# A change to a kernel

A Trainium2 kernel in Tile for eight cores. Each change is traced through the code before it is run; then its result is given, and at the end why.

## The inputs

From the reference program:

~~~python
kernel_name = 'mk_xattn_ffn_d2_seqx_r2_41bdc3'
~~~

The reference program's inputs, by name, type and shape, before any split over the cores:

~~~text
x: bfloat16 [8, 512, 512]
ctx_1024: bfloat16 [8, 512, 512]
L0_xattn_Wq: bfloat16 [512, 512]
L0_xattn_bq: bfloat16 [512]
L0_xattn_Wk: bfloat16 [512, 512]
L0_xattn_bk: bfloat16 [512]
L0_xattn_Wv: bfloat16 [512, 512]
L0_xattn_bv: bfloat16 [512]
L0_xattn_Wo: bfloat16 [512, 512]
L0_xattn_bo: bfloat16 [512]
L0_ffn_Wc: bfloat16 [512, 32, 4]
L0_ffn_bc: bfloat16 [32, 4]
L0_ffn_W1: bfloat16 [32, 4, 512, 32]
L0_ffn_b1: bfloat16 [32, 4, 32]
L0_ffn_W2: bfloat16 [32, 4, 512, 32]
L0_ffn_b2: bfloat16 [32, 4, 512]
L1_xattn_igate_kernel: bfloat16 [1536, 8]
L1_xattn_igate_bias: bfloat16 [8]
L1_xattn_fgate_kernel: bfloat16 [1536, 8]
L1_xattn_fgate_bias: bfloat16 [8]
L1_ffn_W1: bfloat16 [2048, 512]
L1_ffn_b1: bfloat16 [2048]
L1_ffn_W2: bfloat16 [512, 2048]
L1_ffn_b2: bfloat16 [512]
~~~

## The kernel

This version passes the check below.

~~~python
import numpy as np
import concourse.bass as bass
import concourse.tile as tile
from concourse import mybir
from concourse.masks import make_identity
DT = mybir.dt
BF, F32, F16 = DT.bfloat16, DT.float32, DT.float16
A = mybir.ActivationFunctionType
O = mybir.AluOpType
E = mybir.EngineType
X = mybir.AxisListType.X
ALL = ("core_a", "core_b", "hbm")
GROUPS = [list(range(8))]
MAGIC = 12582912.0
HALF = 1536.0
LIMIT = 64.0
TC = 256
NC = 2
def input_shard_spec():
    return {
        "x": (ALL, None, None),
        "ctx_1024": (ALL, None, None),
        "L0_ffn_W1": (ALL, None, None, None),
        "L0_ffn_W2": (ALL, None, None, None),
        "L1_ffn_W1": (ALL, None),
        "L1_ffn_W2": (None, ALL),
    }
def kernel(tc, ins, outs):
    nc = tc.nc
    V, S, P, T_, SY = nc.vector, nc.scalar, nc.gpsimd, nc.tensor, nc.sync
    mmul = T_.matmul
    out = outs[0]
    S.preload_act_table_set("natural_log_exp_and_others")
    from contextlib import ExitStack
    es = ExitStack()
    with es:
        cst = es.enter_context(tc.sbuf_pool(name="cst", bufs=1))
        mm = es.enter_context(tc.tile_pool(name="mm", bufs=8, space=bass.MemoryType.PSUM))
        wk = es.enter_context(tc.sbuf_pool(name="wk", bufs=2))
        one = cst
        def mmt(shape, name, dt=F32):
            return mm.tile(shape, dt, name=name, tag="mm")
        ctx_raw = one.tile([128, 4, 512], BF, name="ctx_raw", tag="q0")
        xr = one.tile([128, 4, 512], BF, name="xr")
        wq = one.tile([128, 4, 512], BF, name="wq", tag="q1")
        wk_ = one.tile([128, 4, 512], BF, name="wk_", tag="q2")
        wv = one.tile([128, 4, 512], BF, name="wv", tag="q3")
        wo = one.tile([128, 4, 512], BF, name="wo")
        def wload(eng, t, w):
            eng.dma_start(out=t[:], in_=w.rearrange("(k p) e -> p k e", p=128))
        w1s = one.tile([128, 2, 512], BF, name="w1s")
        w2s = one.tile([128, 4, 256], BF, name="w2s")
        rows = one.tile([25, 128], BF, name="rows")
        wload(S, ctx_raw, ins["ctx_1024"][0])
        SY.dma_start(out=rows[0:4, :], in_=ins["L0_xattn_bq"][:].rearrange("(k p) -> k p", p=128))
        SY.dma_start(out=rows[4:8, :], in_=ins["L0_xattn_bk"][:].rearrange("(k p) -> k p", p=128))
        SY.dma_start(out=rows[8:24, :], in_=ins["L1_ffn_b1"][:].rearrange("(k p) -> k p", p=128))
        SY.dma_start(out=rows[24:25, :], in_=ins["L0_ffn_bc"][:].rearrange("e s -> (e s)").unsqueeze(0))
        wload(S, wk_, ins["L0_xattn_Wk"][:, :])
        wload(SY, xr, ins["x"][0])
        wload(S, wq, ins["L0_xattn_Wq"][:, :])
        wload(SY, wv, ins["L0_xattn_Wv"][:, :])
        ident = one.tile([128, 128], BF, name="ident")
        make_identity(nc, ident[:])
        def const(name, arr, dt=BF):
            t = one.tile(list(arr.shape), dt, name="c_" + name)
            d = nc.inline_tensor(np.ascontiguousarray(arr, dtype=np.float32), name="k_" + name)
            P.dma_start(out=t[:], in_=d[tuple(slice(None) for _ in arr.shape)])
            return t
        pi = np.arange(128)
        def bcast_row(name, v):
            t = one.tile([128, 512], BF, name=name)
            SY.dma_start(out=t[:], in_=v[:].unsqueeze(0).to_broadcast([128, 512]))
            return t
        bv_b = bcast_row("bv_b", ins["L0_xattn_bv"])
        SY.dma_start(out=w1s[:], in_=ins["L1_ffn_W1"][:].rearrange("(i p) d -> p i d", p=128))
        SY.dma_start(out=w2s[:], in_=ins["L1_ffn_W2"][:].rearrange("(j p) h -> p j h", p=128))
        w1m = one.tile([128, 16, 128], BF, name="w1m", tag="r0")
        w2m = one.tile([128, 16, 128], BF, name="w2m", tag="r1")
        SY.dma_start(out=w2m[:], in_=ins["L0_ffn_W2"][:].rearrange("e s (p j) f -> p (e s) (j f)", j=4))
        SY.dma_start(out=w1m[:], in_=ins["L0_ffn_W1"][:].rearrange("e s (p j) f -> p (e s) (j f)", j=4))
        bo_b = bcast_row("bo_b", ins["L0_xattn_bo"])
        wload(SY, wo, ins["L0_xattn_Wo"][:, :])
        wc = one.tile([128, 4, 128], BF, name="wc")
        SY.dma_start(out=wc[:], in_=ins["L0_ffn_Wc"][:].rearrange("(k p) e s -> p k (e s)", p=128))
        b1m = one.tile([32, 128], BF, name="b1m")
        SY.dma_start(out=b1m[:], in_=ins["L0_ffn_b1"][:].rearrange("e s f -> e (s f)"))
        b2m = one.tile([128, 512], BF, name="b2m")
        SY.dma_start(out=b2m[:], in_=ins["L0_ffn_b2"][:].rearrange("e s d -> (e s) d"))
        gk = one.tile([128, 12, 40], BF, name="gk")
        P.memset(gk[:], 0.0)
        SY.dma_start(out=gk[:, :, 0:8], in_=ins["L1_xattn_igate_kernel"][:].rearrange("(k p) h -> p k h", p=128))
        SY.dma_start(out=gk[:, :, 32:40], in_=ins["L1_xattn_fgate_kernel"][:].rearrange("(k p) h -> p k h", p=128))
        gbi = one.tile([8, 2], BF, name="gbi")
        SY.dma_start(out=gbi[:, 0:1], in_=ins["L1_xattn_igate_bias"][:].unsqueeze(1))
        SY.dma_start(out=gbi[:, 1:2], in_=ins["L1_xattn_fgate_bias"][:].unsqueeze(1))
        b2f_b = bcast_row("b2f_b", ins["L1_ffn_b2"])
        ob32 = const("ob32", (pi[:, None] // 32 == (np.arange(32)[None, :] // 8)))
        identf = const("identf", np.eye(128), F32)
        tie = const("tie", np.broadcast_to(np.linspace(0.0, 1e-6, 32, dtype=np.float32), (128, 32)).copy(), F32)
        blk = np.arange(32)
        selb1 = const("selb1", np.repeat((np.arange(32)[:, None] == blk[None, :]), 32, axis=1).astype(np.float32))
        bmask = const("bmask", (pi[:, None] // 32 == (np.arange(32)[None, :] // 8)))
        ut = np.zeros((128, 1032), np.float32)
        ut[pi, 8 * pi + 8] = 1.0
        utab = const("utab", ut)
        cmask = const("cmask", np.where(pi[:, None] > pi[None, :], -30000.0, 0.0))
        d8 = const("d8", (pi[:, None] % 32 == np.arange(8)[None, :]), F32)
        onesf = one.tile([128, 128], F32, name="onesf")
        V.memset(onesf[:], 1.0)
        ones8 = one.tile([8, 256], F32, name="ones8")
        V.memset(ones8[:], 1.0)
        nln8 = one.tile([128, 1], F32, name="nln8")
        V.memset(nln8[:], -float(np.log(8.0)))
        onesb = one.tile([128, 128], BF, name="onesb")
        V.memset(onesb[:], 1.0)
        onesh = one.tile([128, 1], F16, name="onesh")
        V.memset(onesh[:], 1.0)
        nhalf = one.tile([1, 128], F16, name="nhalf")
        V.memset(nhalf[:], -HALF)
        half = one.tile([128, 1], F32, name="half")
        V.memset(half[:], HALF)
        eps5 = one.tile([128, 1], F32, name="eps5")
        V.memset(eps5[:], 1e-5)
        def cp(e, o, i):
            if e == "v":
                V.tensor_copy(o, i)
            else:
                S.copy(o, i)
        def transp4(dst, src, e):
            ps = mmt([128, 4, 128], "tp", BF)
            for k in range(4):
                T_.transpose(ps[:, k, :], src[:, 128 * k:128 * k + 128], ident[:])
            cp(e, dst, ps[:])
        def layernorm(c, srcs, dst):
            n = len(srcs)
            mv = wk.tile([128, n, 2], F32, name="mv", tag="mv%d" % c, bufs=1)
            for t, s in enumerate(srcs):
                st = wk.tile([128, 6], F32, name="st", tag="st")
                V.bn_stats(st[:], s)
                V.bn_aggr(mv[:, t, :], st[:])
            lv = wk.tile([128, n], F32, name="lv", tag="lv%d" % c, bufs=1)
            rs = wk.tile([128, n], F32, name="rs", tag="rs%d" % c, bufs=1)
            S.activation(lv[:], mv[:, :, 1], A.Ln, bias=eps5[:])
            S.activation(rs[:], lv[:], A.Exp, scale=-0.5)
            for t, s in enumerate(srcs):
                V.tensor_scalar(dst[:, t, :], s, mv[:, t, 0:1], rs[:, t:t + 1], op0=O.subtract, op1=O.mult)
        order = {E.PE, E.DVE, E.Activation}
        ctxT = one.tile([128, 4, 512], BF, name="ctxT")
        cols = one.tile([128, 25], F32, name="cols")
        KT = one.tile([128, 4, 512], BF, name="KT", tag="dc0")
        ksq = one.tile([128, 4, 512], BF, name="ksq", tag="r2")
        kmx = None
        Vaug = one.tile([128, 4, 16, 33], BF, name="Vaug", tag="dc1")
        P.memset(Vaug[:, :, :, 32:33], 1.0)
        def vproj(t):
            ps = mmt([128, 16, 32], "vps")
            for k in range(4):
                mmul(ps[:], lhsT=ctxT[:, k, 128 * t:128 * t + 128], rhs=wv[:, k, :], start=k == 0, stop=k == 3)
            return ps
        def vbias(t, ps):
            V.tensor_tensor(Vaug[:, t, :, 0:32], ps[:], bv_b[:].rearrange("p (h d) -> p h d", d=32), O.add)
        def kproj():
            nonlocal kmx
            for t in range(4):
                transp4(ctxT[:, :, 128 * t:128 * t + 128], ctx_raw[:, t, :], "s")
            colsP = mmt([128, 25], "colsP", BF)
            T_.transpose(colsP[:], rows[:], ident[0:25, 0:25])
            V.tensor_copy(cols[:], colsP[:])
            yield
            for m in range(4):
                ps = mmt([128, 512], "kps")
                for k in range(4):
                    mmul(ps[:], lhsT=wk_[:, k, 128 * m:128 * m + 128], rhs=ctxT[:, k, :], start=k == 0, stop=k == 3)
                S.activation(ksq[:, m, :], ps[:], A.Square, bias=cols[:, 4 + m:5 + m])
                V.tensor_scalar(KT[:, m, :], ps[:], cols[:, 4 + m:5 + m], None, op0=O.add)
                if m % 2:
                    yield
            kmx = normmax(ksq, 512, "kmx")
        scale = 1.0 / float(np.sqrt(32.0))
        def normmax(sq, n, name):
            ps = mmt([128, n], name + "p")
            for hg in range(4):
                mmul(ps[32 * hg:32 * hg + 32, :], lhsT=ob32[:], rhs=sq[:, hg, :], start=True, stop=True, tile_position=(0, 32 * hg))
            m = one.tile([128, 1], F32, name=name)
            V.tensor_reduce(m[:], ps[:], axis=X, op=O.max)
            return m
        QTs, QSs, flags = {}, {}, {}
        def qproj(c):
            xn = wk.tile([128, 2, 512], BF, name="xn", tag="xn%d" % c, bufs=1)
            layernorm(c, [xr[:, 2 * c + t, :] for t in range(2)], xn)
            yield
            xnT = wk.tile([128, 4, TC], BF, name="xnT", tag="xnT%d" % c, bufs=1)
            for t in range(2):
                transp4(xnT[:, :, 128 * t:128 * t + 128], xn[:, t, :], "v")
            yield
            QT = wk.tile([128, 4, TC], BF, name="QT", tag="QT%d" % c, bufs=1)
            qsq = wk.tile([128, 4, TC], BF, name="qsq", tag="xn%d" % c, bufs=1)
            for m in range(4):
                ps = mmt([128, TC], "qps")
                for k in range(4):
                    mmul(ps[:], lhsT=wq[:, k, 128 * m:128 * m + 128], rhs=xnT[:, k, :], start=k == 0, stop=k == 3)
                S.activation(qsq[:, m, :], ps[:], A.Square, bias=cols[:, m:m + 1])
                V.tensor_scalar(QT[:, m, :], ps[:], cols[:, m:m + 1], None, op0=O.add)
            yield
            qmx = normmax(qsq, TC, "qmx%d" % c)
            vp = [vproj(0), vproj(1)] if c == 0 else []
            ind = one.tile([128, 1], BF, name="ind%d" % c)
            V.tensor_scalar(ind[:], qmx[:], kmx[:], (LIMIT / scale) ** 2, op0=O.mult, op1=O.is_gt)
            cnt = mmt([128, 1], "cnt")
            mmul(cnt[:], lhsT=onesb[:], rhs=ind[:], start=True, stop=True)
            sf = one.tile([128, 1], F32, name="sf%d" % c)
            V.tensor_scalar(sf[:], cnt[:], 0.5, None, op0=O.is_lt)
            fl = one.tile([1, 1], DT.int32, name="fl%d" % c)
            V.tensor_scalar(fl[:], cnt[0:1, :], 0.5, None, op0=O.is_gt)
            QS = wk.tile([128, 4, TC], BF, name="QS", tag="xnT%d" % c, bufs=1)
            V.tensor_scalar(QS[:], QT[:], sf[:], None, op0=O.mult)
            QTs[c], QSs[c], flags[c] = QT, QS, fl
            for t, ps in enumerate(vp):
                vbias(t, ps)
        def run(*gens):
            live = [[g, n] for g, n in gens]
            while live:
                for e in list(live):
                    for _ in range(e[1]):
                        if next(e[0], "end") == "end":
                            live.remove(e)
                            break
        xs = one.tile([128, 4, 512], F32, name="xs")
        for t in range(4):
            P.tensor_tensor(xs[:, t, :], xr[:, t, :], bo_b[:], O.add)
        ctxA = one.tile([128, 4, 8, 65], BF, name="ctxA")
        P.memset(ctxA[:, :, :, 64:65], 1.0)
        P.tensor_copy(ctxA[:, :, :, 0:64], ctx_raw[:].rearrange("p t (h d) -> p t h d", d=64))
        Ocs = {}
        def attn(c):
            QS = QSs[c]
            Oc = Ocs[c] = wk.tile([128, 2, 512], BF, name="Oc", tag="Oc%d" % c, bufs=1)
            def values(hg, PT):
                op = mmt([128, 2, 4, 33], "op")
                for t in range(2):
                    for r in range(4):
                        for kt in range(4):
                            mmul(op[:, t, r, :], lhsT=PT[:, r, kt, 128 * t:128 * t + 128],
                                 rhs=Vaug[:, kt, 4 * hg + r, :], start=kt == 0, stop=kt == 3)
                rc = wk.tile([128, 2, 4], F32, name="rc", tag="rc")
                V.reciprocal(rc[:], op[:, :, :, 32])
                V.tensor_tensor(Oc[:, :, 128 * hg:128 * hg + 128].rearrange("p t (r d) -> p t r d", d=32),
                                op[:, :, :, 0:32], rc[:].unsqueeze(3).to_broadcast([128, 2, 4, 32]), O.mult)
            def scores(n):
                hg, kp = n // 2, n % 2
                tl = [mmt([128, 2, TC], "s%d" % r) for r in range(4)]
                for k2 in range(2):
                    kt = 2 * kp + k2
                    for r in range(4):
                        mmul(tl[r][:, k2, :],
                             lhsT=KT[32 * r:32 * r + 32, hg, 128 * kt:128 * kt + 128],
                             rhs=QS[32 * r:32 * r + 32, hg, :], start=True, stop=True)
                return tl
            PTs = {}
            tl = scores(0)
            for n in range(8):
                hg, kp = n // 2, n % 2
                if kp == 0:
                    PTs[hg] = wk.tile([128, 4, 4, TC], BF, name="PT", tag="PT")
                for r in range(4):
                    S.activation(PTs[hg][:, r, 2 * kp:2 * kp + 2, :], tl[r][:], A.Exp, scale=scale)
                if n < 7:
                    tl = scores(n + 1)
                if c == 0 and n < 2:
                    vbias(2 + n, vproj(2 + n))
                if c == 0 and kp == 1:
                    if 0 < hg < 3:
                        load_flag(hg - 1)
                if kp == 0 and hg > 0:
                    values(hg - 1, PTs[hg - 1])
                yield
            values(3, PTs[3])
            yield
        regs = {}
        def load_flag(c):
            regs[c] = nc.values_load(flags[c][0:1, 0:1], min_val=0, max_val=1)
        def exact(c):
            QT, Oc = QTs[c], Ocs[c]
            with tc.If(regs[c] > 0):
                with tc.For_i(0, 4, 1) as hg:
                    for t in range(2):
                        for r in range(4):
                            kh = wk.tile([32, 512], BF, name="kh", tag="q2", bufs=3)
                            V.tensor_copy(kh[:], KT[32 * r:32 * r + 32, bass.ds(hg, 1), :].rearrange("p a b -> p (a b)"))
                            qh = wk.tile([32, 128], BF, name="qh", tag="f1k", bufs=3)
                            V.tensor_copy(qh[:], QT[32 * r:32 * r + 32, bass.ds(hg, 1), 128 * t:128 * t + 128].rearrange("p a b -> p (a b)"))
                            ps = mmt([128, 512], "xs")
                            mmul(ps[:], lhsT=qh[:], rhs=kh[:], start=True, stop=True)
                            nm = wk.tile([128, 2], F32, name="nm", tag="nm")
                            V.tensor_reduce(nm[:, 0:1], ps[:], axis=X, op=O.max)
                            V.tensor_scalar(nm[:, 0:1], nm[:, 0:1], -scale, None, op0=O.mult)
                            pe = wk.tile([128, 512], BF, name="pe", tag="q2", bufs=3)
                            S.activation(pe[:], ps[:], A.Exp, scale=scale, bias=nm[:, 0:1], accum_out=nm[:, 1:2])
                            pet = wk.tile([128, 4, 128], BF, name="pet", tag="q2", bufs=3)
                            transp4(pet[:], pe[:], "v")
                            po = mmt([128, 32], "po")
                            for kt in range(4):
                                mmul(po[:], lhsT=pet[:, kt, :],
                                     rhs=Vaug[:, kt, bass.ds(4 * hg + r, 1), 0:32].rearrange("p a b -> p (a b)"), start=kt == 0, stop=kt == 3)
                            V.reciprocal(nm[:, 1:2], nm[:, 1:2])
                            V.tensor_scalar(Oc[:, t, bass.ds(128 * hg + 32 * r, 32)], po[:], nm[:, 1:2], None, op0=O.mult)
        def oproj(c):
            Oc = Ocs[c]
            OT = wk.tile([128, 4, TC], BF, name="OT", tag="xnT%d" % c, bufs=1)
            for t in range(2):
                transp4(OT[:, :, 128 * t:128 * t + 128], Oc[:, t, :], "v")
            yield
            for t in range(2):
                ps = mmt([128, 512], "ops")
                for k in range(4):
                    mmul(ps[:], lhsT=OT[:, k, 128 * t:128 * t + 128], rhs=wo[:, k, :], start=k == 0, stop=k == 3)
                V.tensor_tensor(xs[:, 2 * c + t, :], ps[:], xs[:, 2 * c + t, :], O.add)
                yield
        def gather(every, mine):
            with tc.collective(replica_groups=GROUPS, shared_outs=[every], sems=1) as cc:
                (recv,) = cc.sems
                cc.remote_dma_broadcast_einops(every, mine, remote_sem=recv, repeat="R p f -> S p R f")
                cc.wait_inc(recv, 16, acquire=[every])
        W = {}
        def prep():
            part = one.tile([128, 2], F32, name="part")
            part_all = one.tile([128, 8, 2], F32, name="part_all")
            V.tensor_reduce(part[:, 0:1], w1s[:].rearrange("p a b -> p (a b)"), axis=X, op=O.add, apply_absolute_value=True)
            V.tensor_reduce(part[:, 1:2], w2s[:].rearrange("p a b -> p (a b)"), axis=X, op=O.add, apply_absolute_value=True)
            gather(part_all[:], part[:])
            yield
            w1a = one.tile([128, 8, 2048], BF, name="w1a", tag="w1a")
            w1o = one.tile([128, 4, 16, 32], BF, name="w1o", tag="r2")
            w2o = one.tile([128, 4, 16, 32], BF, name="w2o", tag="r3")
            P.tensor_copy(w1o[:], w1m[:].rearrange("p e (j f) -> p j e f", j=4))
            P.tensor_copy(w2o[:], w2m[:].rearrange("p e (j f) -> p j e f", j=4))
            gather(w1a[:], w1o[:].rearrange("p j e f -> p (j e f)"))
            yield
            yield
            w2t = one.tile([128, 4, 512], BF, name="w2t", tag="r0")
            for b in range(4):
                ps = mmt([128, 4, 128], "w2p", BF)
                for j in range(4):
                    T_.transpose(ps[:, j, :], w2o[:, j, 4 * b:4 * b + 4, :].rearrange("p e f -> p (e f)"), ident[:])
                V.tensor_copy(w2t[:, b, :].rearrange("p (q j) -> p j q", j=4), ps[:])
            w2a = one.tile([128, 8, 2048], BF, name="w2a", tag="w2a")
            gather(w2a[:], w2t[:].rearrange("p a b -> p (a b)"))
            yield
            psum2 = one.tile([128, 2], F32, name="psum2")
            V.tensor_reduce(psum2[:], part_all[:].rearrange("p r c -> p c r"), axis=X, op=O.add)
            wsp = mmt([128, 2], "wsp")
            mmul(wsp[:], lhsT=onesf[:], rhs=psum2[:], start=True, stop=True)
            ws = one.tile([128, 2], F32, name="ws")
            V.tensor_scalar(ws[:], wsp[:], 1.0 / (2048 * 512), 1e-5, op0=O.mult, op1=O.max)
            nws = one.tile([128, 2], F32, name="nws")
            V.tensor_scalar(nws[:], ws[:], -1.0, None, op0=O.mult)
            iws = one.tile([128, 2], F32, name="iws")
            V.reciprocal(iws[:], ws[:])
            ws127 = one.tile([128, 2], F32, name="ws127")
            V.tensor_scalar(ws127[:], ws[:], 1.0 / 127.0, None, op0=O.mult)
            yield
            def ternary(src, i, name):
                tm = one.tile([128, 1024], F32, name="tern", tag="r1")
                tq = src
                V.tensor_scalar(tq, src, ws[:, i:i + 1], nws[:, i:i + 1], op0=O.min, op1=O.max)
                V.tensor_scalar(tm[:], tq, iws[:, i:i + 1], MAGIC, op0=O.mult, op1=O.add)
                V.tensor_scalar(tq, tm[:], MAGIC, None, op0=O.subtract)
                return tq
            t1 = ternary(w1s[:].rearrange("p a b -> p (a b)"), 0, "t1q")
            yield
            t2 = ternary(w2s[:].rearrange("p a b -> p (a b)"), 1, "t2q")
            yield
            f1t = one.tile([128, 4, 256], BF, name="f1t", tag="r2")
            for i in range(2):
                ps = mmt([128, 4, 128], "f1p", BF)
                for k in range(4):
                    T_.transpose(ps[:, k, :], t1[:, 512 * i + 128 * k:512 * i + 128 * k + 128], ident[:])
                V.tensor_copy(f1t[:, :, 128 * i:128 * i + 128], ps[:])
            yield
            f2t = one.tile([128, 2, 512], F16, name="f2t", tag="r3")
            for i in range(2):
                ps = mmt([128, 4, 128], "f2p", BF)
                for j in range(4):
                    T_.transpose(ps[:, j, :], t2[:, 256 * j + 128 * i:256 * j + 128 * i + 128], ident[:])
                V.tensor_copy(f2t[:, i, :], ps[:].rearrange("p j q -> p (j q)"))
            W.update(w1a=w1a, w2a=w2a, f1t=f1t, f2t=f2t, ws=ws)
        def moe(c):
            xn = wk.tile([128, 2, 512], BF, name="xn2", tag="xn%d" % c, bufs=1)
            layernorm(c, [xs[:, 2 * c + t, :] for t in range(2)], xn)
            yield
            xnT = wk.tile([128, 4, TC], BF, name="xnT2", tag="xnT%d" % c, bufs=1)
            for t in range(2):
                transp4(xnT[:, :, 128 * t:128 * t + 128], xn[:, t, :], "v")
            yield
            lp = mmt([128, 8, 32], "lp")
            for k in range(4):
                mmul(lp[:], lhsT=wc[:, k, :], rhs=xnT[:, k, :], start=k == 0, stop=k == 3)
            L = wk.tile([128, 8, 32], F32, name="L", tag="f1k", bufs=3)
            V.scalar_tensor_tensor(L[:], lp[:], cols[:, 24:25], tie[:].unsqueeze(1).to_broadcast([128, 8, 32]), op0=O.add, op1=O.add)
            mx = wk.tile([128, 8], F32, name="mx", tag="mx%d" % c, bufs=1)
            V.tensor_reduce(mx[:], L[:], axis=X, op=O.max)
            pT = wk.tile([128, TC], BF, name="pT", tag="pT%d" % c, bufs=1)
            V.tensor_tensor(pT[:].rearrange("p (n t) -> p n t", t=32), L[:], mx[:].unsqueeze(2).to_broadcast([128, 8, 32]), O.is_equal)
            yield
            pp = mmt([128, 2, 128], "pp", BF)
            for t in range(2):
                T_.transpose(pp[:, t, :], pT[:, 128 * t:128 * t + 128], ident[:])
            perm = wk.tile([128, 2, 128], BF, name="perm", tag="perm%d" % c, bufs=1)
            V.tensor_copy(perm[:], pp[:])
            yield
            if c:
                yield from after(("moe", 0))
            gT = [one.tile([128, 2, 128, 8], BF, name="gT0", tag="q0"), one.tile([128, 2, 128, 8], BF, name="gT1", tag="q1")]
            for jp in range(2):
                tl = [mmt([128, 512], "g%d" % r) for r in range(4)]
                for j2 in range(2):
                    for t in range(2):
                        for r in range(4):
                            mmul(tl[r][:, (2 * j2 + t) * 128:(2 * j2 + t) * 128 + 128],
                                 lhsT=xn[32 * r:32 * r + 32, t, bass.ds(2 * jp + j2, 128, step=4)],
                                 rhs=perm[32 * r:32 * r + 32, t, :], start=True, stop=True)
                for r in range(4):
                    cp("s" if r == 0 or (c == 1 and r == 2) else "v",
                       gT[jp][:, :, :, bass.ds(r, 2, step=4)].rearrange("p j e t -> p j t e"),
                       tl[r][:].rearrange("p (j t e) -> p j t e", j=2, t=2))
                yield
            w1a, w2a = W["w1a"], W["w2a"]
            inner = wk.tile([128, 32, 32], BF, name="inner", tag="inner", bufs=1)
            for hb in range(2):
                ps = mmt([128, 16, 32], "inp")
                mmul(ps[:], lhsT=b1m[:], rhs=selb1[:, 512 * hb:512 * hb + 512], start=True, stop=False)
                for b16 in range(16):
                    b = 16 * hb + b16
                    w1v = w1a[:, b // 4, :].rearrange("p (j b f) -> p j b f", j=4, b=4)
                    for j in range(4):
                        mmul(ps[:, b16, :], lhsT=w1v[:, j, b % 4, :],
                             rhs=gT[j // 2][:, j % 2, 4 * b:4 * b + 4, :], start=False, stop=j == 3 and b16 == 15)
                V.scalar_tensor_tensor(inner[:, 16 * hb:16 * hb + 16, :], ps[:], 0.0,
                                       bmask[:].unsqueeze(1).to_broadcast([128, 16, 32]), op0=O.max, op1=O.mult)
                yield
            if c:
                ffn_weights()
            PB = one.tile([128, 8, TC], BF, name="PB", tag="q2")
            for g2 in range(4):
                ps = mmt([128, 2, TC], "pbp")
                for g in range(2):
                    for n in range(8):
                        o = 128 * (2 * g2 + g) - n + 8
                        mmul(ps[:, g, 32 * n:32 * n + 32], lhsT=utab[:, o:o + 128],
                             rhs=pT[:, 32 * n:32 * n + 32], start=True, stop=True)
                S.copy(PB[:, 2 * g2:2 * g2 + 2, :], ps[:])
                if g2 % 2:
                    yield
            Ra = [one.tile([128, 4, 512], BF, name="Ra%d" % z, tag="q%d" % z) for z in range(2)]
            for g in range(8):
                ps = mmt([128, 512], "rp")
                for q in range(4):
                    b = 4 * g + q
                    mmul(ps[32 * q:32 * q + 32, :], lhsT=inner[:, b, :],
                         rhs=w2a[:, b // 4, 512 * (b % 4):512 * (b % 4) + 512], start=True, stop=True,
                         tile_position=(0, 32 * q))
                cp("v" if g % 2 else "s", Ra[g // 4][:, g % 4, :], ps[:])
                if g % 2:
                    yield
            for t in range(2):
                yp = mmt([128, 512], "yp")
                mmul(yp[:], lhsT=pT[:, 128 * t:128 * t + 128], rhs=b2m[:], start=True, stop=False)
                for g in range(8):
                    mmul(yp[:], lhsT=PB[:, g, 128 * t:128 * t + 128], rhs=Ra[g // 4][:, g % 4, :], start=False, stop=g == 7)
                V.tensor_tensor(xs[:, 2 * c + t, :], yp[:], xs[:, 2 * c + t, :], O.add)
                yield
        GL = one.tile([128, 512], BF, name="GL")
        P.memset(GL[:], 0.0)
        P.memset(GL[64:72, :], 1.0)
        P.memset(GL[96:104, :], 1.0)
        GB = one.tile([128, TC], BF, name="GB")
        P.memset(GB[:], 0.0)
        P.memset(GB[0:8, :], 1.0)
        P.memset(GB[32:40, :], 1.0)
        gb = one.tile([8, 2], F32, name="gb")
        Fc = one.tile([8, 512], F32, name="Fc")
        Mc = one.tile([8, 512], F32, name="Mc")
        def mlstm(c):
            sl = slice(TC * c, TC * c + TC)
            qn = wk.tile([128, 2, 512], BF, name="qn", tag="xn%d" % c, bufs=1)
            layernorm(c, [xs[:, 2 * c + t, :] for t in range(2)], qn)
            yield
            qT = wk.tile([128, 4, TC], BF, name="qT", tag="xnT%d" % c, bufs=1)
            for t in range(2):
                transp4(qT[:, :, 128 * t:128 * t + 128], qn[:, t, :], "v")
            yield
            gp = mmt([40, TC], "gp")
            for n, k in enumerate((4, 5, 6, 7, 8, 9, 10, 11, 0, 1, 2, 3)):
                mmul(gp[:], lhsT=gk[:, k, :], rhs=qT[:, k, :] if k < 4 else ctxT[:, k % 4, sl], start=n == 0, stop=n == 11)
            if c == 0:
                V.tensor_copy(gb[:], gbi[:])
            def s8(name):
                return wk.tile([8, TC], F32, name=name, tag=name, bufs=1)
            fg, ig, ab, ex = (s8("g_" + q) for q in ("fg", "ig", "ab", "ex"))
            ln, lf, av = ab, ex, fg
            V.tensor_scalar(fg[:], gp[32:40, :], gb[:, 1:2], None, op0=O.add)
            V.tensor_scalar(ig[:], gp[0:8, :], gb[:, 0:1], None, op0=O.add)
            S.activation(ab[:], fg[:], A.Abs)
            S.activation(ex[:], ab[:], A.Exp, scale=-1.0)
            S.activation(ln[:], ex[:], A.Ln, bias=1.0)
            V.scalar_tensor_tensor(lf[:], fg[:], 0.0, ln[:], op0=O.min, op1=O.subtract)
            V.tensor_tensor_scan(Fc[:, sl], ones8[:], lf[:], 0.0 if c == 0 else Fc[:, TC * c - 1:TC * c], op0=O.mult, op1=O.add)
            V.tensor_tensor(av[:], ig[:], Fc[:, sl], O.subtract)
            V.tensor_tensor_scan(Mc[:, sl], av[:], av[:], -1e30 if c == 0 else Mc[:, TC * c - 1:TC * c], op0=O.max, op1=O.max)
            mt = ig
            V.tensor_tensor(mt[:], Fc[:, sl], Mc[:, sl], O.add)
            V.tensor_copy(GL[0:8, sl], av[:])
            V.tensor_tensor(GL[32:40, sl], av[:], GL[0:8, sl], O.subtract)
            nh = wk.tile([8, TC], BF, name="nh", tag="nh", bufs=1)
            V.tensor_scalar(nh[:], Mc[:, sl], -1.0, None, op0=O.mult)
            V.tensor_copy(GB[64:72, :], nh[:])
            V.scalar_tensor_tensor(GB[96:104, :], Mc[:, sl], -1.0, nh[:], op0=O.mult, op1=O.subtract)
            yield
            GR = one.tile([128, 8, TC], BF, name="GR", tag="q3")
            for h in range(8):
                (P if h >= 4 else V).tensor_scalar(GR[:, h, :], GB[:], d8[:, h:h + 1], None, op0=O.mult)
            yield
            mp = mmt([128, 2, 8], "mp")
            for t in range(2):
                T_.transpose(mp[:, t, :], mt[:, 128 * t:128 * t + 128], identf[0:8, 0:8])
            em = wk.tile([128, 2, 8], F32, name="em", tag="em%d" % c, bufs=1)
            V.tensor_scalar(em[:], mp[:], -1.0, 20.0, op0=O.mult, op1=O.min)
            S.activation(em[:], em[:], A.Exp)
            def blocks():
                off = 0
                for J in range(2 * c + 2):
                    i0 = 128 if J == 2 * c + 1 else 0
                    yield J, i0, TC - i0, off
                    off += TC
            yield
            for h2 in range(0, 8, 2):
                Cs = []
                for h in (h2, h2 + 1):
                    pr = slice(64 * (h % 2), 64 * (h % 2) + 64)
                    nb = 1 + c
                    ld = [mmt([128, 512], "ld") for _ in range(nb)]
                    qk = [mmt([128, 512], "qk") for _ in range(nb)]
                    for J, i0, w, off in blocks():
                        b_, o0 = off // 512, off % 512
                        mmul(ld[b_][:, o0:o0 + w], lhsT=GL[:, 128 * J:128 * J + 128], rhs=GR[:, h, i0:i0 + w], start=True, stop=J < 2 * c)
                        if J >= 2 * c:
                            mmul(ld[b_][:, o0:o0 + 128], lhsT=ident[:], rhs=cmask[:], start=False, stop=True)
                        mmul(qk[b_][:, o0:o0 + w], lhsT=ctxT[pr, h // 2, 128 * J:128 * J + 128], rhs=qT[pr, h // 2, i0:i0 + w], start=True, stop=True)
                    DC = one.tile([128, 2, 2, 512], BF, name="DC", tag="dc%d" % (h % 2))
                    D, C = DC[:, 0], DC[:, 1]
                    Cs.append(C)
                    for b_ in range(nb):
                        w = 384 if b_ == nb - 1 else 512
                        S.activation(D[:, b_, 0:w], ld[b_][:, 0:w], A.Exp, bias=nln8[:])
                        V.tensor_tensor(C[:, b_, 0:w], qk[b_][:, 0:w], D[:, b_, 0:w], O.mult)
                    yield
                u = mmt([128, 2, 2, 65], "u")
                for t in range(2):
                    js = [b for b in blocks() if b[0] <= 2 * c + t]
                    for a in range(2):
                        C = Cs[a]
                        for n, (J, i0, w, off) in enumerate(js):
                            bank, o0 = off // 512, off % 512
                            o0 += 128 * t - i0
                            mmul(u[:, t, a, :], lhsT=C[:, bank, o0:o0 + 128], rhs=ctxA[:, J, h2 + a, :], start=n == 0, stop=n == len(js) - 1)
                sq = wk.tile([128, 2, 2, 64], F32, name="sq", tag="f1k", bufs=3)
                S.activation(sq[:], u[:, :, :, 0:64], A.Square)
                ss = wk.tile([128, 2, 2], F32, name="ss", tag="ss")
                V.tensor_reduce(ss[:], sq[:], axis=X, op=O.add)
                n1 = wk.tile([128, 2, 2], F32, name="n1", tag="n1")
                S.activation(n1[:], u[:, :, :, 64], A.Abs)
                V.tensor_tensor(n1[:], n1[:], em[:, :, h2:h2 + 2], O.max)
                V.tensor_scalar(n1[:], n1[:], 1e-6, 1e-3, op0=O.add, op1=O.mult)
                V.tensor_tensor(n1[:], n1[:], n1[:], O.mult)
                V.scalar_tensor_tensor(ss[:], ss[:], 1.0 / 64.0, n1[:], op0=O.mult, op1=O.add)
                S.activation(ss[:], ss[:], A.Ln)
                S.activation(ss[:], ss[:], A.Exp, scale=-0.5)
                hx = wk.tile([128, 2, 2, 64], F32, name="hx", tag="f1k", bufs=3)
                V.tensor_tensor(hx[:], u[:, :, :, 0:64], ss[:].unsqueeze(3).to_broadcast([128, 2, 2, 64]), O.mult)
                xv = xs[:, 2 * c:2 * c + 2, 64 * h2:64 * h2 + 128]
                P.tensor_tensor(xv, xv, hx[:].rearrange("p t h d -> p t (h d)"), O.add)
                yield
        def ffn(c):
            ws = W["ws"]
            sc = wk.tile([128, 2, 4], F32, name="sc", tag="sc%d" % c, bufs=1)
            xq = wk.tile([128, 2, 512], BF, name="xq", tag="xn%d" % c, bufs=1)
            lnf = one.tile([128, 2, 512], F32, name="lnf", tag="q2")
            layernorm(c, [xs[:, 2 * c + t, :] for t in range(2)], lnf)
            for t in range(2):
                xv = lnf[:, t, :]
                V.tensor_reduce(sc[:, t, 0:1], xv, axis=X, op=O.max, apply_absolute_value=True)
                V.tensor_scalar(sc[:, t, 0:1], sc[:, t, 0:1], 1e-5, 1.0 / 127.0, op0=O.max, op1=O.mult)
                V.reciprocal(sc[:, t, 1:2], sc[:, t, 0:1])
                V.tensor_tensor(sc[:, t, 2:3], sc[:, t, 0:1], ws[:, 0:1], O.mult)
                tm = wk.tile([128, 512], F32, name="tq", tag="tq")
                V.tensor_scalar(tm[:], xv, sc[:, t, 1:2], MAGIC, op0=O.mult, op1=O.add)
                V.tensor_scalar(xq[:, t, :], tm[:], MAGIC, sc[:, t, 2:3], op0=O.subtract, op1=O.mult)
                xv = xs[:, 2 * c + t, :]
                P.tensor_tensor(xv, xv, b2f_b[:], O.add)
            f1a, f2a = W["f1a"], W["f2a"]
            yield
            xqT = wk.tile([128, 4, TC], BF, name="xqT", tag="xnT%d" % c, bufs=1)
            for t in range(2):
                transp4(xqT[:, :, 128 * t:128 * t + 128], xq[:, t, :], "v")
            G = [wk.tile([128, 8, TC], F32, name="G%d" % z, tag="PT") for z in range(2)]
            yield
            am = wk.tile([128, 2, TC], F32, name="am", tag="am", bufs=1)
            def gv(h2):
                return G[h2 // 4][:, 2 * (h2 % 4):2 * (h2 % 4) + 2, :]
            for h2 in range(8):
                ps = mmt([128, 2, TC], "hps")
                for i in range(2):
                    for k in range(4):
                        mmul(ps[:, i, :], lhsT=f1a[:, h2, 256 * k + 128 * i:256 * k + 128 * i + 128], rhs=xqT[:, k, :], start=k == 0, stop=k == 3)
                for i in range(2):
                    S.activation(gv(h2)[:, i, :], ps[:, i, :], A.Gelu, bias=cols[:, 8 + 2 * h2 + i:9 + 2 * h2 + i])
                if h2 % 2:
                    z = h2 // 2
                    V.tensor_reduce(am[:, min(z, 1), :], G[z // 2][:, 4 * (z % 2):4 * (z % 2) + 4, :].rearrange("p h t -> p t h"),
                                    axis=X, op=O.max, apply_absolute_value=True)
                    if z:
                        V.tensor_tensor(am[:, 0, :], am[:, 0, :], am[:, 1, :], O.max)
            mp = mmt([128, 2, 128], "amp")
            for t in range(2):
                T_.transpose(mp[:, t, :], am[:, 0, 128 * t:128 * t + 128], identf[:])
            hs = wk.tile([128, 2, 2], F32, name="hs", tag="hs%d" % c, bufs=1)
            V.tensor_reduce(hs[:, :, 0], mp[:], axis=X, op=O.max)
            V.tensor_scalar(hs[:, :, 0], hs[:, :, 0], 1e-5, 1.0 / 127.0, op0=O.max, op1=O.mult)
            V.reciprocal(hs[:, :, 1], hs[:, :, 0])
            rb = mmt([128, 2, 128], "rb")
            for t in range(2):
                dg = wk.tile([128, 128], F32, name="dg", tag="f1k", bufs=3)
                V.tensor_scalar(dg[:], identf[:], hs[:, t, 1:2], None, op0=O.mult)
                mmul(rb[:, t, :], lhsT=onesf[:], rhs=dg[:], start=True, stop=True)
            rbs = wk.tile([128, TC], F32, name="rbs", tag="rbs", bufs=1)
            V.tensor_copy(rbs[:], rb[:].rearrange("p a b -> p (a b)"))
            V.tensor_scalar(hs[:, :, 0], hs[:, :, 0], ws[:, 1:2], None, op0=O.mult)
            yield
            if c == 0:
                cp_ = mmt([1, 512], "cs")
                for k in range(16):
                    mmul(cp_[:], lhsT=onesh[:], rhs=f2a[:, k // 2, 512 * (k % 2):512 * (k % 2) + 512], start=k == 0, stop=k == 15)
                cs = one.tile([1, 512], F16, name="cs")
                V.tensor_copy(cs[:], cp_[:])
                W["cs"] = cs
            Q = [one.tile([128, 8, TC], F16, name="Q%d" % z, tag="q%d" % z) for z in range(2)]
            for h2 in range(8):
                tm = wk.tile([128, 2, TC], F32, name="tg", tag="tq")
                (P if h2 % 3 == 1 else V).tensor_tensor(tm[:], gv(h2), rbs[:].unsqueeze(1).to_broadcast([128, 2, TC]), O.mult)
                S.activation(Q[h2 // 4][:, 2 * (h2 % 4):2 * (h2 % 4) + 2, :], tm[:], A.Identity, bias=half[:])
                if c == 0 and h2 % 4 == 3:
                    yield
            ot = wk.tile([128, 2, 512], BF, name="ot", tag="Oc%d" % c, bufs=1)
            for t in range(2):
                op = mmt([128, 512], "fo")
                for h2 in range(8):
                    for i in range(2):
                        mmul(op[:], lhsT=Q[h2 // 4][:, 2 * (h2 % 4) + i, 128 * t:128 * t + 128], rhs=f2a[:, h2, 512 * i:512 * i + 512],
                             start=h2 == 0 and i == 0, stop=False)
                    if c == 0 and h2 % 4 == 3:
                        yield
                mmul(op[:], lhsT=nhalf[:], rhs=W["cs"][:], start=False, stop=True)
                V.scalar_tensor_tensor(ot[:, t, :], op[:], hs[:, t, 0:1], xs[:, 2 * c + t, :], op0=O.mult, op1=O.add)
                ev = W["eva"][:, 2 * c + t]
                gather(ev, ot[:, t, :])
                for q in range(4):
                    (SY if q % 2 else S).dma_start(
                        out=out[2 * q:2 * q + 2, TC * c + 128 * t:TC * c + 128 * t + 128, :].rearrange("q p d -> p q d"),
                        in_=ev[:, 2 * q:2 * q + 2, :])
            yield
        def ffn_weights():
            fa = one.tile([128, 2, 8, 1024], BF, name="fa", tag="w1a")
            f1a, f2a = fa[:, 0], fa[:, 1].bitcast(F16)
            gather(f1a, W["f1t"][:].rearrange("p a b -> p (a b)"))
            gather(fa[:, 1], W["f2t"][:].bitcast(BF).rearrange("p a b -> p (a b)"))
            W.update(f1a=f1a, f2a=f2a)
        done = set()
        def after(what):
            while what not in done:
                yield
        def chunk(c):
            if c:
                yield from second
            exact(c)
            yield from oproj(c)
            yield from moe(c)
            done.add(("moe", c))
            if c:
                yield from after(("mlstm", 0))
            yield from mlstm(c)
            done.add(("mlstm", c))
            if c == 0:
                yield from after(("moe", 1))
                W["eva"] = one.tile([128, 4, 8, 512], BF, name="eva", tag="w2a")
            yield from ffn(c)
        with tc.manual_schedule(engines=order):
            run((kproj(), 1), (qproj(0), 1))
            first, q1, pr = attn(0), qproj(1), prep()
            next(first)
            next(q1)
            next(pr)
        run((first, 1), (q1, 1), (pr, 1))
        second = attn(1)
        next(second)
        next(second)
        with tc.manual_schedule(engines={E.PE}):
            run((chunk(0), 1), (chunk(1), 1))
~~~

## The check

Each version is built for the chip and then run in the instruction-level simulator with its race detector on. The run must end, and the outputs must be finite and agree with the reference within bounds. A version can fail by a data race, a semaphore race, a deadlock, NaN or inf, wrong values, a read of memory that it has not written, or a refusal by the build. The simulator fills memory that was never written with NaN and refuses most reads of bytes that still belong to an earlier tile. Tile gives a tile its slot at its first write; tiles of one tag take their slots in the order in which the code first writes them, while other ready work may be reordered; a deadlock over slots is found when the kernel is built.

## Change 1, to the kernel above

~~~diff
--- before.py
+++ after.py
@@ -283,6 +283,8 @@
         def exact(c):
             QT, Oc = QTs[c], Ocs[c]
             with tc.If(regs[c] > 0):
+                ps, pb = mmt([128, 512], "xs"), mmt([128, 512], "xb")
+                pt, po = pb[:, 0:256].bitcast(BF).rearrange("p (k q) -> p k q", k=4), pb[:, 256:288]
                 with tc.For_i(0, 4, 1) as hg:
                     for t in range(2):
                         for r in range(4):
@@ -290,7 +292,6 @@
                             V.tensor_copy(kh[:], KT[32 * r:32 * r + 32, bass.ds(hg, 1), :].rearrange("p a b -> p (a b)"))
                             qh = wk.tile([32, 128], BF, name="qh", tag="f1k", bufs=3)
                             V.tensor_copy(qh[:], QT[32 * r:32 * r + 32, bass.ds(hg, 1), 128 * t:128 * t + 128].rearrange("p a b -> p (a b)"))
-                            ps = mmt([128, 512], "xs")
                             mmul(ps[:], lhsT=qh[:], rhs=kh[:], start=True, stop=True)
                             nm = wk.tile([128, 2], F32, name="nm", tag="nm")
                             V.tensor_reduce(nm[:, 0:1], ps[:], axis=X, op=O.max)
@@ -298,13 +299,14 @@
                             pe = wk.tile([128, 512], BF, name="pe", tag="q2", bufs=3)
                             S.activation(pe[:], ps[:], A.Exp, scale=scale, bias=nm[:, 0:1], accum_out=nm[:, 1:2])
                             pet = wk.tile([128, 4, 128], BF, name="pet", tag="q2", bufs=3)
-                            transp4(pet[:], pe[:], "v")
-                            po = mmt([128, 32], "po")
+                            for k in range(4):
+                                T_.transpose(pt[:, k, :], pe[:, 128 * k:128 * k + 128], ident[:])
+                            V.tensor_copy(pet[:], pt)
                             for kt in range(4):
-                                mmul(po[:], lhsT=pet[:, kt, :],
+                                mmul(po, lhsT=pet[:, kt, :],
                                      rhs=Vaug[:, kt, bass.ds(4 * hg + r, 1), 0:32].rearrange("p a b -> p (a b)"), start=kt == 0, stop=kt == 3)
                             V.reciprocal(nm[:, 1:2], nm[:, 1:2])
-                            V.tensor_scalar(Oc[:, t, bass.ds(128 * hg + 32 * r, 32)], po[:], nm[:, 1:2], None, op0=O.mult)
+                            V.tensor_scalar(Oc[:, t, bass.ds(128 * hg + 32 * r, 32)], po, nm[:, 1:2], None, op0=O.mult)
         def oproj(c):
             Oc = Ocs[c]
             OT = wk.tile([128, 4, TC], BF, name="OT", tag="xnT%d" % c, bufs=1)
@@ -704,5 +706,5 @@
         second = attn(1)
         next(second)
         next(second)
-        with tc.manual_schedule(engines={E.PE}):
+        with tc.manual_schedule(engines=order):
             run((chunk(0), 1), (chunk(1), 1))
~~~

### Trace

1. Hunks, in the diff's order.
 - Hunk 1, inside `with tc.If(regs[c] > 0):` and before `For_i`: `ps, pb = mmt([128, 512], "xs"), mmt([128, 512], "xb")`, two tiles of tag `mm` (8 PSUM slots, 2048 bytes a partition each). `pt` is `pb[:, 0:256]` seen as bf16 `[128, 4, 128]`, and `po` is `pb[:, 256:288]` fp32.
 - Hunk 2 removes the per-trip `ps`.
 - Hunk 3 puts the transposes into `pt` and the values product into `po`, both in the bank of `pb`; the `transp4` tile and the old `po` tile go.
 - Hunk 4: the last `manual_schedule` takes `order` = {PE, DVE, Activation} in place of {PE}.

2. Shapes and bytes of the aliases. 256 fp32 are 1024 bytes, which as bf16 are 512 elements; `"p (k q) -> p k q", k=4` gives q=128, so `pt` covers bytes 0 to 1023. `po` covers bytes 1024 to 1151. The sum is below 2048, and the two do not overlap. `bitcast` to a narrower type must multiply the last dimension; the printed code only casts between 2-byte types, so the width change rests on the usual meaning of the call.

3. Operand legality. `T_.transpose(pt[:, k, :], pe[:, ...], ident[:])` writes bf16 from bf16, as `transp4` does with its bf16 tile. The Trainium skill (PSUM page) says that a transpose of 2-byte elements writes pairs as words, and lands each element correctly when runs are even and start on a 4-byte boundary. Each k starts at 256k bytes and has 128 elements, so the condition holds. `V.tensor_copy(pet[:], pt)` has one PSUM input and an SBUF output. The last `tensor_scalar` reads fp32 from `po` with an SBUF pointer scalar. All are legal.

4. Does the shared bank spoil a sum? The order within one (t, r) is four transposes, the copy of `pt`, then four matmuls with `start=kt == 0`. The first matmul clears the bits of the whole bank, not its data. No partial sum is open in `pt`, and `po` sums over kt=0..3 with no transpose between, since PE is in program order and the next transposes come after kt=3. The next trip's transposes clear the bits again, but `po` then restarts at kt=0. Values stay right for r=0, for a middle r=2 and t=1, and for the last r=3.

5. Can DVE read the bank while PE writes it? The matmuls into `po` read `pet`, which the copy from `pt` writes; that dependency puts PE after the read. The next (t, r) transposes against the `tensor_scalar` that reads `po`: different columns, same bank. Tile orders two engines on one bank within one tensor, so the write waits although the bytes differ. `ps`: the matmul of the next r writes what `V.tensor_reduce` and `S.activation` read; both are accesses of the same tile and are ordered. Between hg trips the loop's back edge is a full barrier. No collision follows.

6. First write inside the loop. `ps` is first written at hg=0, t=0, r=0 by the matmul with `start=True`, and `pt` by the transposes before the copy; `po` by kt=0 before its read. No read precedes its write. On hg=1, 2, 3 the same instructions run on the same slots. No other `mm` tile is written inside the loop, so a release at the end of the body cannot hand the bank to another tile before the next trip. How the builder accepts a tile requested outside a `For_i` and first written inside it is not shown in the printed lines; it remains a build risk.

7. Slots at the If for c=0. `second` has run n=0 and n=1, and `tl = scores(2)` leaves four `mm` tiles whose Exp comes in a later step. Four slots remain and the block needs two. For c=1 `second` is exhausted, so its four are gone, and chunk 0 finishes its PSUM tiles in each step at that stage. The `wk` tag `q2` has 3 slots for `kh`, `pe`, `pet`; each next `kh` needs only a tile whose readers came before.

8. Now the order of DVE and ACT. Question: does any tile need a slot whose holder is read later in code order? Then an in-order engine could stop for ever.
 - `mm` while `attn(1)` runs: four `tl` at each yield. `scores(n+1)` follows the Exps of the four before, so 8 slots hold both sets. Chunk 0's steps meanwhile are `oproj` (two `tp`, then `ops`), the layernorm, two more `tp`, `lp`, `pp`; each is consumed in its step.
 - Chunk 1's scores stop at n=6, its fifth step. `moe(0)`'s four `g` tiles come after three oproj yields and four moe yields, later than that; even 4+4 would fit.
 - `PT`, 2 slots: hg=2's tile is written after `values(0)` in code order, and hg=3's after `values(1)`.

9. Tags shared across chunks, later.
 - `gT` and `Ra` (`q0`, `q1`) and `PB` (`q2`) of `moe(1)` wait in code for `("moe", 0)`.
 - `GR` (`q3`), `DC` and `g_fg` to `g_ex`: `mlstm(1)` is held by `after(("mlstm", 0))`. `KT` and `Vaug` (`dc0`, `dc1`) are last read in `exact(1)`, about chunk 1's seventh step; `mlstm(0)` comes after nearly twenty of chunk 0's.
 - `ffn(0)` starts when both `moe(1)` and `mlstm(0)` are done, about when `mlstm(1)` starts. It has about 10 steps; `mlstm(1)` has 16 or so. Thus `G`, `Q`, `am`, `rbs` of `ffn(1)` are written after `ffn(0)` is over.
 - `fo` is held over yields: one slot beside `mlstm(1)`'s four `ld`/`qk` tiles and one `u`. That fits.
 - `f1k` (`qh`, `L`, `sq`, `hx`, `dg`) and `tq` are written and read in the same step.

10. Waits that now sit in an ordered ACT stream: `S.dma_start` of `out` reads `ev`, filled by `gather(ev, ot[:, t, :])`. What the gather needs, `ot` from DVE, precedes it in code on every core, as do its PE matmuls. ACT stalls there but nothing earlier depends on a later ACT instruction. `fa` takes tag `w1a` after both `inner` loops of `moe(1)`, and `eva` takes `w2a` after `("moe", 1)`. Code order therefore has no cycle.

11. The Pool remains free to reorder. Its `tg` write at h2=1 needs the `tq` slot released by an earlier DVE or ACT reader; its `xs` additions feed later layernorms. These edges all point forward in code.

12. Weighing. No ordering fault, alias or slot cycle was found. The riskiest new access is `po` beside `pt` in one bank, closed by the bank-level dependency and by `start=kt == 0`. What remains is the builder's treatment of a tile first written in a loop below its request, and of ordered DVE and ACT around the If; a deadlock at build would be the likeliest failure. The forecast is a pass.

Verdict before the run: it passes the check (chance of passing: 70 in 100).

### Result

The version passed the check.

## Why change 1 passed

A near version deadlocked:

~~~text
concourse.bass_interp.DeadlockException: Deadlock detected!
Tile xs_911 (needed by I-894, BassTileConditionalBlock from kernel.py::285) is waiting for a slot of tag 'mm' of pool 'mm' (bufs=8); only 4 of that tag's slots are held (by s0_880, s1_881, s2_882, s3_883), but this control-flow block can't start until as many are free as its body uses.
Tile fa_2278 (needed by I-2279, InstRemoteDMABroadcastHostgenTriggerAnt from kernel.py::321) is waiting for a slot of tag 'w1a' of pool 'cst' (bufs=1); all of that tag's slots are held by w1a_455.
If the tiles on a line above must be live at the same time, raise bufs= for their tag or give some of them another tag.
[cut]
~~~

From that version to this one:

~~~diff
--- before.py
+++ after.py
@@ -284,4 +284,6 @@
             QT, Oc = QTs[c], Ocs[c]
             with tc.If(regs[c] > 0):
+                ps, pb = mmt([128, 512], "xs"), mmt([128, 512], "xb")
+                pt, po = pb[:, 0:256].bitcast(BF).rearrange("p (k q) -> p k q", k=4), pb[:, 256:288]
                 with tc.For_i(0, 4, 1) as hg:
                     for t in range(2):
@@ -291,5 +293,4 @@
                             qh = wk.tile([32, 128], BF, name="qh", tag="f1k", bufs=3)
                             V.tensor_copy(qh[:], QT[32 * r:32 * r + 32, bass.ds(hg, 1), 128 * t:128 * t + 128].rearrange("p a b -> p (a b)"))
-                            ps = mmt([128, 512], "xs")
                             mmul(ps[:], lhsT=qh[:], rhs=kh[:], start=True, stop=True)
                             nm = wk.tile([128, 2], F32, name="nm", tag="nm")
@@ -299,11 +300,12 @@
                             S.activation(pe[:], ps[:], A.Exp, scale=scale, bias=nm[:, 0:1], accum_out=nm[:, 1:2])
                             pet = wk.tile([128, 4, 128], BF, name="pet", tag="q2", bufs=3)
-                            transp4(pet[:], pe[:], "v")
-                            po = mmt([128, 32], "po")
+                            for k in range(4):
+                                T_.transpose(pt[:, k, :], pe[:, 128 * k:128 * k + 128], ident[:])
+                            V.tensor_copy(pet[:], pt)
                             for kt in range(4):
-                                mmul(po[:], lhsT=pet[:, kt, :],
+                                mmul(po, lhsT=pet[:, kt, :],
                                      rhs=Vaug[:, kt, bass.ds(4 * hg + r, 1), 0:32].rearrange("p a b -> p (a b)"), start=kt == 0, stop=kt == 3)
                             V.reciprocal(nm[:, 1:2], nm[:, 1:2])
-                            V.tensor_scalar(Oc[:, t, bass.ds(128 * hg + 32 * r, 32)], po[:], nm[:, 1:2], None, op0=O.mult)
+                            V.tensor_scalar(Oc[:, t, bass.ds(128 * hg + 32 * r, 32)], po, nm[:, 1:2], None, op0=O.mult)
         def oproj(c):
             Oc = Ocs[c]
~~~

The risk is slots at `exact(0)`. `second` has been advanced twice, so `tl = scores(2)` holds four of the eight `mm` slots. With `engines=order`, the Exps that read them stay behind the conditional block in code order.

The message gives the rule: a control-flow block cannot start until as many slots are free as its body uses. Here `ps, pb = mmt([128, 512], "xs"), mmt([128, 512], "xb")` asks for two, and four are free.

The near version requested `xs`, the `tp` of `transp4`, and `po` in each of eight unrolled (t, r) trips, 24 requests. Its message shows only s0 to s3 held and the block refused, so the body counted more than four; the exact count is not printed. `fa_2278` waiting on `w1a_455` is likely a consequence, since the readers of `w1a` come after the block. The build stopped, so nothing reached a chip.

The first kernel had the same tiles, but `engines={E.PE}` let those Exps go ahead of the block. Sharing a bank between `pt` and `po` is safe: nothing accumulates in `pt`, `start=kt == 0` restarts `po`, and Tile orders DVE against PE within one tensor's bank.

The trace in hindsight. The forecast was right, and step 7 decided it: "Four slots remain and the block needs two", which the near version's message confirms from the other side. Step 8, "four `tl` at each yield", is false for the last two yields of `attn(1)`: no `scores` follows n=7, so none is held then. Step 9, "about chunk 1's seventh step", should be the eighth: six loop yields and one after `values(3)` come before `exact(1)`. Step 11, "its `xs` additions feed later layernorms", is false for the `b2f_b` additions in `ffn`, which feed `ot`; that edge also points forward in code. None of these changes the outcome. Other counts hold: 19 chunk 0 yields before `mlstm(0)`, 10 in `ffn(0)`, 17 in `mlstm(1)`. The result settles the open doubts of steps 2 and 6: the widening-count `bitcast` and tiles requested outside `For_i` and first written inside it are accepted.

To carry over. When a manual schedule fixes the order of more engines around a conditional block, count the slots still held by tiles whose readers come after the block, and compare the rest with all the slots the block's body uses.
